# A change to a kernel

A Trainium2 kernel in raw Bass. Each change is traced through the code before it is run; then its result is given, and at the end why.

## The inputs

The reference program's inputs, by name, type and shape:

~~~text
L0_attn_x: float32 [16, 512, 256]
L0_attn_qkv_w: float32 [256, 768]
L0_attn_qkv_b: float32 [768]
L0_attn_rq_w: float32 [256, 64]
L0_attn_rq_b: float32 [64]
L0_attn_rkv_w: float32 [256, 128]
L0_attn_rkv_b: float32 [128]
L0_attn_rout_w: float32 [64, 256]
L0_attn_rout_b: float32 [256]
L0_attn_out_w: float32 [256, 256]
L0_attn_out_b: float32 [256]
L0_attn_gl_w: float32 [16, 1]
L0_attn_gr_w: float32 [16, 1]
L0_ffn_gate_w: float32 [8, 256]
L0_ffn_w_gate: float32 [8, 256, 352]
L0_ffn_w_up: float32 [8, 256, 352]
L0_ffn_w_down: float32 [8, 352, 256]
L0_ffn_sw_gate: float32 [256, 704]
L0_ffn_sw_up: float32 [256, 704]
L0_ffn_sw_down: float32 [704, 256]
~~~

## The kernel

This version passes the check below. Parts that the changes do not touch are left out, as marked.

~~~python
import concourse.bass as bass
from concourse import mybir
from contextlib import ExitStack
from math import prod
class Steps:
    def __init__(self, sem, per, before=0):
        self.sem, self.per, self.before, self.at, self.done = sem, per, before, 0, None
    def begin(self, seq):
        self.seq, self.at = seq, 0
    def next(self):
        self.at += 1
        return self.sem, self.before + self.seq * self.per + self.at
# ... lines 13 to 49 left out
class Rounds:
# ... lines 51 to 61 left out
    def count(self, seq, name, past):
        b, k = self.where[name]
        n = seq + self.stage[name]
        return sum(self.present(r, b) for r in range(n)) + self.present(n, b, k + past)
# ... lines 66 to 71 left out
def sandwich_kernel(nc, x, qkv_w, qkv_b, rq_w, rq_b, rkv_w, rkv_b, rout_w, rout_b, out_w, out_b, gl_w, gr_w,
                    gate_w, w_gate, w_up, w_down, sw_gate, sw_up, sw_down, out):
    f32, f32r, i32 = mybir.dt.float32, mybir.dt.float32r, mybir.dt.int32
    ALU, ACT, AX = mybir.AluOpType, mybir.ActivationFunctionType, mybir.AxisListType
    P = 128
    SEQS, S, D = x.shape
    T = S // P
    C = D // P
    HEADS, HD = 16, D // 16
    G, HG = 4, 4
    PAD = P // HG
    WIN = 2 * P
    LAT, LH = 64, 4
    LC = S // LAT
    DA = D + HEADS
    E, F = w_gate.shape[0], w_gate.shape[2]
    FS = sw_gate.shape[1]
    SCALE = HD ** -0.5
    HALVES, PER_HALF = 2, HEADS // 2
    PAIR = P // 2
    TERMS = 3 * HD
    SPREAD = 16 * 2 * 3 * 2
    VC = HD + 1
    UNITS, SLOTS = G * T, 4
    AHEAD, LAG = 7, 3
# ... lines 97 to 103 stand in the diff
            return ctx.enter_context(nc.semaphore(name))
        SB = ctx.enter_context(nc.psum_tensor("bank01", [P, 2, 512], f32))
        KB = ctx.enter_context(nc.psum_tensor("bank23", [P, 2, 512], f32))
        banks = [t[:, k, :] for t in (SB, KB) for k in range(2)]
        psum = banks + [ctx.enter_context(nc.psum_tensor(f"bank{b}", [P, 512], f32)) for b in range(4, 8)]
        ident = ctx.enter_context(nc.sbuf_tensor("ident", [P, P], f32))
        HALF = SEQS // 2
        TILES = SEQS * T
        REGION = SEQS * S + P
        BLOCKS = 2 * TILES + E - 1
        NBLK = BLOCKS + 1
        FCS = -(-FS // P)
        FCE = -(-F // P)
        fs = [min(P, FS - n * P) for n in range(FCS)]
        fe = [min(P, F - n * P) for n in range(FCE)]
        TOP_SCALE, TOP_EPS = 2.5, 1e-20
        CHUNKS = E * C
        R = 4
        assert NBLK % 2 == 0 and CHUNKS == SEQS
        phase = ExitStack()
# ... lines 124 to 134 left out
        table = sb("table", [1, 2, NBLK], i32)
# ... lines 136 to 140 left out
        grid_i = sb("grid_i", [1, NBLK + E], i32)
        numbers = sb("numbers", [1, NBLK + E])
        iota_i = sb("iota_i", [P, 2, E + 1], i32)
        spare_rows = sb("spare_rows", [P, E + 1], i32)
# ... lines 145 to 149 left out
        arena = sb("arena", [P, 2 * T * D + C * S])
# ... lines 151 to 160 left out
        before = sb("before", [P, P])
# ... lines 162 to 169 left out
        line = sb("line", [1, 3, NBLK])
        cum_i = sb("cum_i", [P, E], i32)
        LONG = words(ws_h, oh_all, pos_all, index_all, ws_l, table, lg_all, weight, member, counts, moved_by, grid_i, numbers,
            iota_i, spare_rows, cum, wd_l, wsd_h, wsd_l, rows_a)
# ... lines 174 to 176 left out
        wd_h = sb("wd_h", [P, FCE, E, D], f32r)
# ... lines 178 to 216 left out
        with attention:
# ... lines 218 to 312 left out
            uses = [["k0", "v0", "v2", "r1", "r2", "k1", "lT0", "xT1", "mix1", "out1"],
                    ["q0", "v1", "r0", "v3", "a2", "r3", "q1", "xT0", "mix0", "out0", "ls1"],
                    ["m1", "rkv", "a0", "a1", "m2", "a3", "rq", "m3", "lT1", "lo", "m0", "ls0"]]
            stage = {name: 1 for names in uses for name in names}
            stage.update({name: 0 for name in ("xT0", "xT1")})
            stage.update({name: 2 for name in ("m1", "m2", "m3", "lT0", "lT1", "lo")})
# ... lines 319 to 338 left out
            for c in range(C):
                rows = slice(c * P, (c + 1) * P)
                loads.append((wv_f[:, c, :, 0:HD], qkv_w[rows, 2 * D:3 * D].rearrange("p (h d) -> p h d", d=HD)))
                loads.append((wout_f[:, c, :], out_w[rows, :]))
                loads.append((wrq_f[:, c, 0:LAT], rq_w[rows, :]))
                loads.append((wrk[:, c, :], rkv_w[rows, 0:LAT]))
                loads.append((wrv[:, c, :], rkv_w[rows, LAT:2 * LAT]))
            loads.append((wrout[0:LAT, 0:D], rout_w))
            loads.append((wrout[LAT:LAT + 1, 0:D], rout_b.rearrange("(a n) -> a n", a=1)))
            loads.append((bv[:, :, 0:HD], qkv_b[2 * D:3 * D].partition_broadcast(P).rearrange("p (h d) -> p h d", d=HD)))
            loads.append((bout, out_b.partition_broadcast(P)))
            loads.append((gl[:, :], gl_w.rearrange("d a -> (d a)").partition_broadcast(P)))
            loads.append((gr[:, :], gr_w.rearrange("d a -> (d a)").partition_broadcast(P)))
            loads.append((brv[:, :], rkv_b[LAT:2 * LAT].partition_broadcast(P)))
            loads.append((brq[0:LAT, :], rq_b.rearrange("(n a) -> n a", a=1)))
            loads.append((brk[0:LAT, :], rkv_b[0:LAT].rearrange("(n a) -> n a", a=1)))
            for par in range(2):
                row = par * PAIR + TERMS
                for buf in range(2):
                    loads.append((kS[row:row + 1, buf, :, :].bitcast(f32), ones.unsqueeze(1).to_broadcast([1, HEADS // 2, S])))
# ... lines 359 to 364 stand in the diff
            stage_in, chunk_high, stage_split = sem("stage_in"), sem("chunk_high"), sem("stage_split")
            counted, table_ready, spare_ready = sem("counted"), sem("table_ready"), sem("spare_ready")
            spare_cleared, spare_zeroed = sem("spare_cleared"), sem("spare_zeroed")
            rows_in = {kind: [sem(f"rows_{kind}{u}_in") for u in range(2)] for kind in "ab"}
            scattered = {kind: [sem(f"rows_{kind}{u}_scattered") for u in range(2)] for kind in "ab"}
            xh2_ready, copied_a = sem("xh2_ready"), sem("copied_a")
            pos_ready, member_ready = sem("pos_ready"), sem("member_ready")
            h_ready, hh_ready, hl_ready = sem("h_ready"), sem("hh_ready"), sem("hl_ready")
            h_used, ys_stored = sem("h_used"), sem("ys_stored")
            step_route, step_end, step_weight = sem("step_route"), sem("step_end"), sem("step_weight")
            index_ready, exp_ready, weights_known = sem("index_ready"), sem("exp_ready"), sem("weights_known")
            small = Rounds([["xT0b", "lgb", "xT0a", "lga"], ["rkb", "xT1b", "rka", "xT1a"]],
                           {"xT0b": 0, "lgb": 0, "xT0a": 0, "lga": 0, "rkb": 1, "rka": 1, "xT1b": 0, "xT1a": 0},
                           HALF, [sem("small_full0"), sem("small_full1")], [sem("small_free0"), sem("small_free1")])
            SM = [psum[6], psum[7]]
            again = Rounds([["x0"], ["x1"]], {"x0": 0, "x1": 0}, HALF, [sem("again_full0"), sem("again_full1")],
                           [sem("again_free0"), sem("again_free1")])
            gates2 = Banks([[f"g{n}" for n in range(0, FCS, 2)], [f"g{n}" for n in range(1, FCS, 2)]],
                           [sem("gate_full0"), sem("gate_full1")], [sem("gate_free0"), sem("gate_free1")])
            ys = Banks([["y0"], ["y1"]], [h_used, h_used], [sem("ys_free0"), sem("ys_free1")])
# ... lines 385 to 438 left out
            def hidden(dve, i, n, h_f):
# ... lines 440 to 443 left out
                nc.vector.tensor_tensor(h_f[r, n % 2, :], h_f[r, n % 2, :], up[r, :], ALU.mult).then_inc(h_ready, 1)
# ... lines 445 to 505 left out
            route, ending = Steps(step_route, ROUTE_STEPS), Steps(step_end, END_STEPS)
# ... lines 507 to 510 left out
            def over_e(ap):
                return ap.unsqueeze(2).to_broadcast([P, T, E])
            def over_t(ap):
                return ap.unsqueeze(1).to_broadcast([P, T, E])
            m1, k1, m2, k2 = (rt1[:, k, :] for k in range(4))
            L, eq, key, oh1, rest, oh2, both, cpre = (rt[:, k, :, :] for k in range(8))
            def largest(dve, scores_, m, k, oh):
                step_on(dve, route, nc.vector.tensor_reduce(m, scores_, AX.X, ALU.max))
                step_on(dve, route, nc.vector.tensor_tensor(eq, scores_, over_e(m), ALU.is_equal))
                step_on(dve, route, nc.vector.tensor_tensor(key, eq, over_t(falling[:, :]), ALU.mult))
                step_on(dve, route, nc.vector.tensor_reduce(k, key, AX.X, ALU.max))
# ... lines 522 to 529 left out
            def choose_first(dve, kind, m):
# ... lines 531 to 534 left out
                step_on(dve, route, nc.vector.scalar_tensor_tensor(rest, oh1, NEG, L, ALU.mult, ALU.add))
# ... lines 536 to 543 left out
            def choose_second(dve, kind, m):
# ... lines 545 to 551 left out
                step_on(dve, route, nc.vector.tensor_tensor(both, oh1, oh2, ALU.add))
                step_on(dve, route, nc.vector.tensor_copy(cpre[:, 0, :], member[:, :]))
                for t in range(1, T):
                    step_on(dve, route, nc.vector.tensor_tensor(cpre[:, t, :], cpre[:, t - 1, :], both[:, t - 1, :], ALU.add))
                nc.vector.tensor_tensor(member[:, :], cpre[:, T - 1, :], both[:, T - 1, :], ALU.add).then_inc(member_ready, 1)
            def place(dve, kind, m):
# ... lines 558 to 561 left out
                nc.vector.tensor_tensor(eq, SM[small.bank(name)][:, 0:T * E].rearrange("p (t x) -> p t x", t=T),
                                over_t(base[:, :]), ALU.add).then_inc(small.free(name), 1)
                dve.wait_ge(*small.read(m, name))
                for k, oh in ((0, oh1), (1, oh2)):
                    step_on(dve, route, nc.vector.tensor_tensor(key, oh, eq, ALU.mult))
                    step_on(dve, route, nc.vector.tensor_reduce(pos_f[:, :, k], key, AX.X, ALU.add))
# ... lines 568 to 571 left out
            def routing_constants(dve):
                ending.begin(0)
# ... lines 574 to 576 left out
                step_on(dve, ending, nc.vector.tensor_copy(numbers[:, :], grid_i[:, :]))
                for x_ in range(E):
                    op = nc.vector.memset(base[:, x_:x_ + 1], float(x_ * REGION))
                step_on(dve, ending, op)
# ... lines 581 to 589 left out
            def shared_high_part(act, n):
                full, hi, _ = shared_pieces[n]
# ... lines 592 to 595 left out
                nc.scalar.activation(hi, full, ACT.Copy).then_inc(shared_high, 1)
            def shared_low_part(dve, n):
                full, hi, lo = shared_pieces[n]
# ... lines 599 to 601 left out
                if n == SHARED - 1:
                    zero, rest = slice(0, P // 2), slice(P // 2, P)
                    nc.vector.tensor_tensor(lo[zero, :], hi[zero, :].bitcast(f32), hi[zero, :].bitcast(f32), ALU.subtract)
                    full, hi, lo = full[rest, :], hi[rest, :], lo[rest, :]
                nc.vector.tensor_tensor(lo, full, hi.bitcast(f32), ALU.subtract).then_inc(shared_split, 1)
# ... lines 607 to 701 left out
            def _(pool_):
# ... lines 703 to 722 left out
                e.affine_select(out=from_prev[:, :], in_=from_prev[:, :], compare_op=ALU.is_ge, fill=0.0,
                                base=0, pattern=[[1, P]], channel_multiplier=-1)
                e.affine_select(out=mask_f, in_=mask_f, compare_op=ALU.is_ge, fill=NEG,
# ... lines 726 to 728 left out
                e.affine_select(out=rqT[:, :], in_=rqT[:, :], compare_op=ALU.is_ge, fill=0.0,
                                base=LAT * LC, pattern=[[1, S]], channel_multiplier=-LC)
                e.affine_select(out=rk_mask[:, :, :], in_=rk_mask[:, :, :], compare_op=ALU.is_ge, fill=0.0,
                                base=0, pattern=[[-HD, LH], [0, LAT]], channel_multiplier=1).then_inc(consts, 1)
                pool_.wait_ge(consts, 2)
                e.affine_select(out=rqT[:, :], in_=rqT[:, :], compare_op=ALU.is_ge, fill=0.0,
                                base=LC - 1 - LAT * LC, pattern=[[-1, S]], channel_multiplier=LC)
                e.affine_select(out=rk_mask[:, :, :], in_=rk_mask[:, :, :], compare_op=ALU.is_ge, fill=0.0,
# ... lines 737 to 752 left out
                def weigh_latents(i, n):
# ... lines 754 to 757 left out
                    e.tensor_tensor(part, part, r.unsqueeze(2).to_broadcast([P, 2 * LH, LAT]), ALU.mult).then_inc(lat_ready, 1)
                def latent_keys(i):
# ... lines 760 to 762 left out
                    e.tensor_tensor(rkD[0:LAT, :, :], rk_mask[0:LAT, :, :], rk_t[0:LAT, :].unsqueeze(1).to_broadcast([LAT, LH, LAT]),
                                    ALU.mult).then_inc(keys_ready, 1)
                def latent_values(i):
                    if i > 0:
                        pool_.wait_ge(*front.filled(i - 1, "lo"))
                    e.tensor_tensor(rvD[:, :, :], rv_mask[:, :, :], rv_t[:, :].unsqueeze(1).to_broadcast([P, 2, LAT]),
                                    ALU.mult).then_inc(values_ready, 1)
                def weigh_remote(i, p):
# ... lines 771 to 774 left out
                    e.tensor_tensor(remote, remote, gate_s[:, 0, ts, :].unsqueeze(3).to_broadcast([P, 2, HEADS, HD]), ALU.mult
                                    ).then_inc(remote_weighed, 1)
                def mix(i, p):
# ... lines 778 to 780 left out
                    e.tensor_tensor(both.rearrange("p t (n d) -> p t n d", d=HD), loc[:, 2 * p:2 * p + 2, :, 0:HD],
                                    both.rearrange("p t (n d) -> p t n d", d=HD), ALU.add).then_inc(mixed_ready, 1)
                def constants():
# ... lines 784 to 790 left out
                    e.iota(iota_i[:, 0, :], pattern=[[REGION, E + 1]], base=0, channel_multiplier=1)
                    e.iota(iota_i[:, 1, 0:E], pattern=[[-1, E]], base=E, channel_multiplier=0)
                    e.iota(grid_i[:, 0:NBLK], pattern=[[1, NBLK]], base=0, channel_multiplier=0)
                    e.iota(grid_i[:, NBLK:], pattern=[[1, E]], base=0, channel_multiplier=0).then_inc(ffn_consts, 1)
# ... lines 795 to 821 left out
            def _(act):
# ... lines 823 to 845 left out
                def pooled(i):
# ... lines 847 to 849 left out
                    e.activation(pool2[:, :, :, :], pool[:, :, :].unsqueeze(2).to_broadcast([P, C, 2, LAT]), ACT.Copy,
# ... lines 851 to 925 left out
                def latent_out(i):
                    act.wait_ge(*front.filled(i, "lo"))
                    if i > 0:
                        act.wait_ge(*front.filled(i - 1, "r3"))
                    e.activation(latT[0:LAT, :], FB[front.bank("lo")][0:LAT, :],
                                 ACT.Copy).then_inc(front.free("lo"), 1)
# ... lines 932 to 1034 left out
            def _(dve):
# ... lines 1036 to 1040 left out
                def link(steps, op):
                    s, value = steps.next()
                    op.then_inc(s, 1)
                    dve.wait_ge(s, value)
# ... lines 1045 to 1050 left out
                for full in [wv_f[:, c, :, :] for c in range(C)] + [bv[:, :, :]]:
                    link(setup, e.tensor_tensor(wtmp, full[:, :, 0:HD], gl[:, :].unsqueeze(1).to_broadcast([P, HEADS, HD]), ALU.mult))
                    link(setup, e.tensor_reduce(full[:, :, HD], wtmp, AX.X, ALU.add))
                link(setup, e.tensor_tensor(wtmp, wrout[:, 0:D].rearrange("p (h d) -> p h d", d=HD),
                                            gr[:, :].unsqueeze(1).to_broadcast([P, HEADS, HD]), ALU.mult))
                link(setup, e.tensor_reduce(wrout[:, D:DA], wtmp, AX.X, ALU.add))
                e.tensor_reduce(center[:, 0:C], wout_f, AX.X, ALU.add)
                link(setup, e.tensor_reduce(center[:, C:C + 1], bout, AX.X, ALU.add))
                link(setup, e.tensor_scalar(center[:, :], center[:, :], 1.0 / D, None, ALU.mult))
# ... lines 1060 to 1075 left out
                for full, hi, lo in ((wv_f, wv_h, wv_l), (wrq_f, wrq_h, wrq_l), (wout_f, wout_h, wout_l)):
                    link(setup, e.tensor_copy(hi[:], full))
                    op = e.tensor_tensor(lo[:], full, hi[:].bitcast(f32), ALU.subtract)
# ... lines 1079 to 1088 left out
                def variance(steps, k):
# ... lines 1090 to 1092 left out
                    e.tensor_scalar(var[:, k, :], mv[:, k, :, 1], EPS, None, ALU.add).then_inc(var_ready[k], 1)
# ... lines 1094 to 1096 left out
                def shifts(k, i):
                    dve.wait_ge(rstd_ready[k], i + 1)
                    e.scalar_tensor_tensor(shift[:, k // 2, :], mv[:, k, :, 0], -1.0, rstd[:, k, :], ALU.mult, ALU.mult
                                           ).then_inc(shift_known[k // 2], 1)
                def maxima(i, u):
# ... lines 1102 to 1105 left out
                    else:
                        dve.wait_ge(score_full, UNITS * i + u + 1)
                        e.copy_predicated(out=own, mask=from_prev[:, :].bitcast(i32).unsqueeze(1).to_broadcast([P, HG, P]), data=prev
                                          ).then_inc(score_merged, 1)
                        dve.wait_ge(score_merged, MERGED * i + g * (T - 1) + b)
                    e.tensor_reduce(row_max[:, g, :, b], own, AX.X, ALU.max).then_inc(score_free, 1)
                def latents_a(i, n):
                    lat_a[n].begin(i)
                    name = f"ls{n}"
                    if n == 0 and (i > 0):
                        dve.wait_ge(*front.filled(i - 1, "lo"))
                    dve.wait_ge(*front.filled(i, name))
                    m = lat_s[:, 0, 2 * n:2 * n + 2, :]
                    link(lat_a[n], e.tensor_reduce(m, FB[front.bank(name)][:, :].rearrange("p (t h l) -> p t h l", t=2, h=LH), AX.X, ALU.max))
                    m = m.rearrange("p t h -> p (t h)")
                    link(lat_a[n], e.tensor_scalar(m, m, NEG / 2, None, ALU.max))
                    e.tensor_tensor(lat[:, 2 * n:2 * n + 2, :, :].rearrange("p t h l -> p (t h) l"),
                                    FB[front.bank(name)][:, :].rearrange("p (a l) -> p a l", l=LAT),
                                    m.unsqueeze(2).to_broadcast([P, 2 * LH, LAT]), ALU.subtract).then_inc(front.free(name), 1)
                    lat_a[n].end()
                def latents_sum(i):
# ... lines 1127 to 1130 left out
                    link(lat_b, e.tensor_reduce(s, flat, AX.X, ALU.add))
# ... lines 1132 to 1136 left out
                def xT_low(i, c):
# ... lines 1138 to 1141 left out
                    op = e.tensor_reduce(pool[:, c, :], src[:, :].rearrange("p (l k) -> p l k", k=LC), AX.X, ALU.add)
# ... lines 1143 to 1146 left out
                def head_low(i, j, half):
                    name = "qk"[j] + str(half)
                    dve.wait_ge((qh_ready, kh_ready)[j], HALVES * i + half + 1)
                    e.scalar_tensor_tensor(qk_l[:, j, :], FB[front.bank(name)][:, :], bqk[:, j, half:half + 1],
                                           qk_h[:, j, :].bitcast(f32), ALU.add, ALU.subtract
                                           ).then_inc(front.free(name), 1)
                least, inverse, z, e_, share = (gate_s[:, k, :, :] for k in range(5))
                def gate_in(i):
# ... lines 1155 to 1160 left out
                    link(gates, e.tensor_tensor(least, loc[:, :, :, HD], inverse, ALU.mult))
                    e.tensor_tensor(z, rem[:, :, D:DA], least, ALU.add).then_inc(z_ready, 1)
                def gate_out(i):
                    dve.wait_ge(sig_exp, i + 1)
                    link(gates, e.tensor_scalar(least, e_, 1.0, None, ALU.add))
                    link(gates, e.reciprocal(share, least))
                    e.tensor_tensor(inverse, inverse, share, ALU.mult)
                    e.tensor_scalar(least, share, -1.0, 1.0, ALU.mult, ALU.add).then_inc(gate_known, 1)
                    dve.wait_ge(gate_known, i + 1)
                    gates.end()
                def gate_mix(i, p):
                    ts = slice(2 * p, 2 * p + 2)
                    local = loc[:, ts, :, 0:HD]
                    e.tensor_tensor(local, local, inverse[:, ts, :].unsqueeze(3).to_broadcast([P, 2, HEADS, HD]), ALU.mult
# ... lines 1175 to 1190 left out
                def residual_add(i, ts):
# ... lines 1192 to 1194 left out
                    for t in ts:
                        op = e.scalar_tensor_tensor(x_res[:, t, :], att[:, t, :], rstd[:, 1, t:t + 1], x_res[:, t, :], ALU.mult, ALU.add)
# ... lines 1197 to 1304 left out
            def _(pe):
# ... lines 1306 to 1310 left out
                def window(i, buf, u):
# ... lines 1312 to 1315 left out
                    if b == 0:
                        for par in range(2):
                            own = SB[:, par, :].rearrange("p (t w) -> p t w", t=2)[:, :, P:WIN]
                            e.matmul(own, ident_r[:, :], mask_first[:, :].unsqueeze(1).to_broadcast([P, 2, P]),
                                     start=True, stop=False, skip_group_check=True)
                    lo, w = (P, P) if b == 0 else (0, WIN)
                    k0 = max(b - 1, 0) * P
                    for hh in range(2):
                        for par in range(2):
                            rows, tile = slice(par * PAIR, par * PAIR + TERMS), 2 * g + hh
                            op = e.matmul(SB[:, par, hh * WIN + lo:(hh + 1) * WIN], qS[rows, buf, tile, b * P:(b + 1) * P],
# ... lines 1327 to 1376 left out
                def latent_values(i):
                    pe.wait_ge(values_ready, i + 1)
                    pe.wait_ge(*front.drained(i, "lo"))
                    for hp in range(2):
                        pe.wait_ge(*front.read(i, f"lT{hp}"))
                        part = slice(hp * LAT // 2, (hp + 1) * LAT // 2)
                        op = e.matmul(FB[front.bank("lo")][part, :], rvD[:, hp, part], latpT[:, hp, :], start=True, stop=True)
                    op.then_inc(front.full("lo"), 1)
# ... lines 1385 to 1439 left out
                def remote(i, t):
                    name = f"r{t}"
                    if t == 0:
                        pe.wait_ge(*front.read(i, "lo"))
# ... lines 1444 to 1565 left out
        with ffn:
# ... lines 1567 to 1569 left out
            blk_stored = [sem("blk_stored0"), sem("blk_stored1")]
            bx_full, bx_high, bx_low = sem("bx_full"), sem("bx_high"), sem("bx_low")
            bg_full, bg_silu, bh_ready = sem("bg_full"), sem("bg_silu"), sem("bh_ready")
            bt_full, bt_high, bt_low = sem("bt_full"), sem("bt_high"), sem("bt_low")
            by_full, by_read = sem("by_full"), sem("by_read")
            down_high, down_low = sem("down_high"), sem("down_low")
            shared = ExitStack()
            with shared:
                zeros = arena[:, 2 * T * D + C * S - D:2 * T * D + C * S]
                work, row = (arena[0:1, k * NBLK * E:(k + 1) * NBLK * E].rearrange("a (b x) -> a b x", x=E) for k in range(2))
                assert 2 * NBLK * E <= 2 * T * D + C * S - D
                @block.sync
                def _(sp):
                    def expert_chunk(k):
                        if k >= CHUNKS:
                            return
                        reached(sp, stage_split, k)
                        x_, c = k // C, k % C
                        for j, w in ((0, w_gate), (1, w_up)):
                            sp.dma_start(chunk_in[:, j * F:(j + 1) * F], w[x_, c * P:(c + 1) * P, :]).then_inc(stage_in, 16)
# ... lines 1590 to 1596 stand in the diff
                    expert_chunk(0)
                    load_rows(sp, "b", 2)
                    sp.wait_ge(shared_split, SHARED)
                    for n in range(FCE):
                        sp.dma_start(wd_f[0:fe[n], n, :, :], w_down[:, n * P:n * P + fe[n], :].rearrange("e p d -> p e d")
                                     ).then_inc(down_in, 16)
                    for m in range(HALF):
                        expert_chunk(2 * m + 1)
                        if m > 0:
                            load_rows(sp, "b", m + 2)
                            expert_chunk(2 * m + 2)
                        load_rows(sp, "a", m + 2)
                        if m == 0:
                            expert_chunk(2)
                        if m == HALF - 1:
                            clear_spare_rows()
                        for name in ("y0", "y1"):
                            sp.wait_ge(*ys.read(m, name))
                        sp.dma_start(ys_dram[m].rearrange("(t p) d -> p t d", p=P), y_sb[:, :, :]).then_inc(ys_stored, 16)
                @block.gpsimd
                def _(gp):
                    e = nc.gpsimd
                    def scatter(kind, m):
                        gp.wait_ge(pos_ready, item_of(kind, m) + 1)
                        slot = 2 * (m % 2) + (0 if kind == "b" else 1)
                        for t in range(T):
                            for k in range(2):
                                e.indirect_dma_start(out=xg_dram, out_offset=bass.IndirectOffsetOnAxis(ap=pos[:, slot, t, k:k + 1], axis=0),
                                                     in_=items[kind][:, m % 2, t, :], in_offset=None).then_inc(scattered[kind][m % 2], 16)
                    def split_chunk(k):
                        hi, lo = (w[:, k, :, :].rearrange("p k f -> p (k f)") for w in (wgu_h, wgu_l))
                        gp.wait_ge(stage_in, 32 * (k + 1))
                        e.tensor_copy(hi, chunk_in[:, :]).then_inc(chunk_high, 1)
                        gp.wait_ge(chunk_high, k + 1)
                        e.tensor_tensor(lo, chunk_in[:, :], hi.bitcast(f32), ALU.subtract).then_inc(stage_split, 1)
                    for m in range(HALF):
# ... lines 1633 to 1638 left out
                        split_chunk(2 * m + 1)
                        if m == HALF - 1:
                            gp.wait_ge(*small.filled(HALF - 1, "lga"))
                            e.memset(zeros, 0.0).then_inc(spare_cleared, 1)
                        if m > 0:
                            scatter("a", m)
                @block.scalar
                def _(act):
                    def result(m):
                        reached(act, ys_stored, 16 * m)
                        for n in range(2):
                            shared_result(act, m, n, lambda n: y_sb[:, 2 * n:2 * n + 2, :].rearrange("p t d -> p (t d)"))
                    for m in range(HALF):
                        if m > 0:
                            hidden_high(act, m, 0, h_f, h_h)
                            result(m - 1)
                        for n in range(1, FCS):
                            if m > 0 or n > 4:
                                first_chunk(act, m, n)
# ... lines 1658 to 1663 stand in the diff
                    def link(steps, op):
                        s, value = steps.next()
                        op.then_inc(s, 1)
                        dve.wait_ge(s, value)
                    def expert_blocks():
                        dve.wait_ge(counted, 1)
                        link(ending, e.tensor_copy(counts[:, :], SM[0][:, 0:E]))
                        link(ending, e.tensor_tensor(base_p[:, 0:E], base_p[:, 0:E], counts[:, :], ALU.add))
                        e.tensor_copy(spare_rows[:, :], base_p[:, :]).then_inc(spare_ready, 1)
                        nb, ca, cb, excl = (cum[:, k, :] for k in range(4))
                        link(ending, e.tensor_scalar(cum_i[:, :], counts[:, :], float(P - 1), None, ALU.add))
                        link(ending, e.tensor_scalar(cum_i[:, :], cum_i[:, :], P.bit_length() - 1, None, ALU.logical_shift_right))
                        link(ending, e.tensor_copy(nb, cum_i[:, :]))
                        src, dst = nb, ca
                        for d in (1, 2, 4):
                            link(ending, e.tensor_copy(dst[:, 0:d], src[:, 0:d]))
                            link(ending, e.tensor_tensor(dst[:, d:E], src[:, d:E], src[:, 0:E - d], ALU.add))
                            src, dst = dst, (cb if dst is ca else ca)
                        incl = src
                        link(ending, e.tensor_tensor(excl, incl, nb, ALU.subtract))
                        link(ending, e.scalar_tensor_tensor(excl, excl, -float(P), base[:, :], ALU.mult, ALU.add))
                        rise = nb
# ... lines 1686 to 1710 stand in the diff
                            dve.wait_ge(stored, 32 * SEQS)
                        if m > 0:
                            hidden(dve, m, 0, h_f)
                            hidden_low(dve, m, 0, h_f, h_h, h_l)
                            hidden(dve, m, 1, h_f)
                            place(dve, "b", m)
                            take_logits(dve, "a", m)
                            hidden_low(dve, m, 1, h_f, h_h, h_l)
                            hidden(dve, m, 2, h_f)
                            choose_first(dve, "a", m)
                            if m == HALF - 1:
                                choose_second(dve, "a", m)
                            hidden_low(dve, m, 2, h_f, h_h, h_l)
                            hidden(dve, m, 3, h_f)
                            if m < HALF - 1:
                                choose_second(dve, "a", m)
                            hidden_low(dve, m, 3, h_f, h_h, h_l)
                        place(dve, "a", m)
                        hidden(dve, m, 4, h_f)
# ... lines 1730 to 1784 left out
            with experts:
# ... lines 1786 to 1789 left out
                def first_part_over(eng):
                    eng.wait_ge(ys_stored, 16 * HALF)
                    for kind in "ab":
                        for u in range(2):
                            eng.wait_ge(scattered[kind][u], 16 * 2 * T * (HALF // 2))
                    eng.wait_ge(spare_zeroed, 16 * (E + 1))
                    eng.wait_ge(table_ready, 1)
                @block.sync
                def _(sp):
                    first_part_over(sp)
                    def load(b, n):
                        row = sp.value_load(table[0:1, 0, bass.ds(b, 1)], min_val=0, max_val=E * REGION)
                        sp.dma_start(bx[:, n, :], xg_dram[bass.ds(row, P), :]).then_inc(blk_loaded[n], 16)
                    def store(b, n):
                        sp.wait_ge(by_read, b + 1)
                        sp.dma_start(yg_dram[bass.ds(b * P, P), :], b_y[:, n, :]).then_inc(blk_stored[n], 16)
                    for b in range(4):
                        load(b, b)
                    sp.dma_start(rows_a[:, 0, :, :], xn2_dram[HALF].rearrange("(t p) d -> p t d", p=P)).then_inc(rows_in["a"][0], 16)
                    def load_next(b, n):
                        sp.wait_ge(bx_full, b - 3)
# ... lines 1811 to 1816 stand in the diff
                            store(4 * j + n, n % 2)
                    sp.wait_ge(weights_known, 1)
                    sp.dma_start(rows_a[:, 1, :, :], xn2_dram[HALF + 1].rearrange("(t p) d -> p t d", p=P)).then_inc(rows_in["a"][1], 16)
                    for b in range(NBLK - 8, NBLK):
                        if b + 6 < NBLK:
                            load_next(b + 6, (b + 6) % 4)
                        store(b, b % 2)
                @block.scalar
                def _(act):
                    e = nc.scalar
                    first_part_over(act)
                    e.activation(probs, lg_all[:, :, :], ACT.Exp).then_inc(exp_ready, 1)
                    def rows_high(b, u):
                        act.wait_ge(bx_full, b + 1)
                        e.activation(bxT_h[:, u, :, :].rearrange("p c n -> p (c n)"), psum[6 + u][:, 0:D], ACT.Copy).then_inc(bx_high, 1)
                    def gate(b, u):
                        act.wait_ge(bg_full, b + 1)
                        e.activation(b_h[:, u, :], psum[u][:, 0:F], ACT.Silu).then_inc(bg_silu, 1)
                    def hidden_turned(b, u):
                        act.wait_ge(bt_full, b + 1)
                        e.activation(bhT_h[:, u, 0:FULL, :].rearrange("p n k -> p (n k)"), psum[4][:, 0:FULL * P], ACT.Copy)
                        e.activation(bhT_h[0:REST, u, FULL, :], psum[4][0:REST, FULL * P:(FULL + 1) * P], ACT.Copy).then_inc(bt_high, 1)
                    def result(b, u, j):
                        act.wait_ge(by_full, b + 1)
                        if not isinstance(b, int) or b >= 2:
                            act.wait_ge(blk_stored[u], 16 * j)
# ... lines 1843 to 1848 stand in the diff
                    def step(b, u, j=None):
                        if not isinstance(b, int) or b < NBLK:
                            gate(b, u)
                        if not isinstance(b, int) or b + 2 < NBLK:
                            rows_high(b + 2, u)
                        if not isinstance(b, int) or 1 <= b <= NBLK:
                            hidden_turned(b - 1, 1 - u)
                        if not isinstance(b, int) or b >= 2:
                            result(b - 2, u, b // 2 - 1 if isinstance(b, int) else j)
                    for b in range(4):
                        step(b, b % 2)
                    with act.Fori(1, NBLK // 2 - 2) as j:
                        for u in range(2):
                            step(2 * j + u + 2, u, j)
                    for b in range(NBLK - 2, NBLK + 1):
                        step(b, b % 2)
                    again_high(act, 0)
                    step(NBLK + 1, 1)
                @block.vector
                def _(dve):
# ... lines 1869 to 1874 left out
                    def gated_hidden(b, u):
                        dve.wait_ge(bg_silu, b + 1)
                        e.tensor_tensor(b_h[:, u, :], b_h[:, u, :], psum[2 + u][:, 0:F], ALU.mult).then_inc(bh_ready, 1)
# ... lines 1878 to 1889 left out
                    def step(b, u):
                        if not isinstance(b, int) or b < NBLK:
                            gated_hidden(b, u)
                        if not isinstance(b, int) or b + 2 < NBLK:
                            rows_low(b + 2, u)
                        if not isinstance(b, int) or 1 <= b <= NBLK:
                            hidden_low(b - 1, 1 - u)
                    prepare = Steps(step_weight, WEIGHT_STEPS)
                    def link(op):
                        s, value = prepare.next()
                        op.then_inc(s, 1)
                        dve.wait_ge(s, value)
                    z, p1, p2, s_ = (z_sum[:, k, :] for k in range(4))
                    def move_rows(k):
                        link(e.tensor_tensor(picked, oh_all[:, k, :, :], moved_by[:, :].unsqueeze(1).to_broadcast([P, TILES, E]), ALU.mult))
                        link(e.tensor_reduce(moved, picked, AX.X, ALU.add))
                        op = e.tensor_tensor(index_all[:, :, k], pos_all[:, :, k], moved, ALU.add)
# ... lines 1907 to 1910 left out
                    def sum_of_probs():
                        link(e.tensor_reduce(z, probs, AX.X, ALU.add))
                        link(e.reciprocal(s_, z))
                    def chosen_prob(k):
                        p_ = (p1, p2)[k]
                        link(e.tensor_tensor(picked, probs, oh_all[:, k, :, :], ALU.mult))
                        link(e.tensor_reduce(p_, picked, AX.X, ALU.add))
                        link(e.tensor_tensor(p_, p_, s_, ALU.mult))
                    def scale_weights():
                        link(e.scalar_tensor_tensor(z, p1, TOP_EPS, p2, ALU.add, ALU.add))
                        link(e.reciprocal(s_, z))
                        for k, p_ in ((0, p1), (1, p2)):
                            op = e.scalar_tensor_tensor(weight[:, k, :], p_, TOP_SCALE, s_, ALU.mult, ALU.mult)
# ... lines 1924 to 1941 left out
                    with dve.Fori(0, (NBLK - 2 - AHEAD_OF_LOOP) // 2) as j:
                        for u in range(2):
                            step(2 * j + u + AHEAD_OF_LOOP, u)
                    for b in range(NBLK - 2, NBLK + 1):
# ... lines 1946 to 1948 left out
                def _(pe):
                    e = nc.tensor
                    first_part_over(pe)
                    def expert_of(b):
                        return pe.value_load(table[0:1, 1, bass.ds(b, 1)], min_val=0, max_val=E - 1)
# ... lines 1954 to 1961 left out
                    def block_gate_up(b, u, x_):
# ... lines 1963 to 1965 left out
                        for c in range(C):
                            for k in range(2):
                                wh, wl = (w[:, bass.ds(x_ * C + c, 1), k, :].rearrange("p a f -> p (a f)") for w in (wgu_h, wgu_l))
# ... lines 1969 to 1981 left out
                    def down(b, u, x_):
# ... lines 1983 to 1985 left out
                        for n in range(FCE):
                            wh, wl = (w[0:fe[n], n, bass.ds(x_, 1), :].rearrange("p a d -> p (a d)") for w in (wd_h, wd_l))
# ... lines 1988 to 1992 left out
                    def step(b, u, m, j=None, chosen=None):
# ... lines 1994 to 1998 left out
                        else:
                            this = expert_of(b) if b < NBLK else None
                            earlier = expert_of(b - 2) if b >= 2 else None
                        if always or b < NBLK:
                            block_gate_up(b, u, this)
                        if always:
                            if m - 2 not in chosen:
                                chosen[m - 2] = expert_of(b - 2)
                            elif m < 5:
                                chosen[m + 1] = expert_of(b + 1)
                            earlier = chosen[m - 2]
                        if always or b + 2 < NBLK:
                            turn_rows(b + 2, u, (m + 2) % 4, (b + 2) // 4 if j is None else j + (m + 2) // 4)
                        if always or 1 <= b <= NBLK:
                            turn_hidden(b - 1, 1 - u)
                        if always or b >= 2:
                            down(b - 2, u, earlier)
                    turn_rows(0, 0, 0, 0)
                    turn_rows(1, 1, 1, 0)
# ... lines 2018 to 2023 stand in the diff
                            step(4 * j + m, m % 2, m, j, chosen)
                    for b in range(NBLK - 2, NBLK + 2):
                        if b == NBLK:
                            pe.wait_ge(bx_low, NBLK)
                            again_turn(pe, 0)
                        step(b, b % 2, b)
            PAIRS = SEQS // 2
            DIRECT = SEQS - 1
            fin_loaded = [sem(f"fin_loaded{u}") for u in range(R)]
            gathered = [sem(f"gathered{u}") for u in range(R)]
            summed = sem("summed")
            shift_ready, scaled = sem("shift_ready"), sem("scaled")
            out_stored, step_last = [sem(f"out_stored{u}") for u in range(R)], sem("step_last")
            last = ExitStack()
            with last:
                def sb(name, shape, dt=f32):
                    return last.enter_context(nc.sbuf_tensor(name, shape, dt))
                def second_part_over(eng):
                    for n in range(2):
                        eng.wait_ge(blk_stored[n], 16 * (NBLK // 2))
# ... lines 2044 to 2078 left out
                def _(gp):
# ... lines 2080 to 2083 left out
                    def gather(p, v_):
# ... lines 2085 to 2089 left out
                        for t in range(T):
                            for k in range(2):
                                e.indirect_dma_start(out=f_y[:, u, k, t, :], out_offset=None, in_=yg_dram,
                                                     in_offset=bass.IndirectOffsetOnAxis(ap=index_all[:, T * s + t, k:k + 1], axis=0)
                                                     ).then_inc(gathered[u], 16)
                    def add_to_output(p):
                        for s in (2 * p, 2 * p + 1):
                            u = slot_of(s)
                            gp.wait_ge(scaled, s + 1)
                            gp.dma_start(out[s].rearrange("(t p) d -> p t d", p=P), f_ys[:, u, :, :], accum_op=ALU.add
# ... lines 2100 to 2149 left out
                def _(dve):
                    e = nc.vector
                    steps = Steps(step_last, LAST_STEPS)
                    def link(steps, op):
                        s, value = steps.next()
                        op.then_inc(s, 1)
                        dve.wait_ge(s, value)
# ... lines 2157 to 2161 left out
                    def add_expert(p, v_, k, part):
# ... lines 2163 to 2173 left out
                        for t in part:
                            op = e.scalar_tensor_tensor(f_ys[:, u, t, :], f_y[:, u, k, t, :], weight[:, k, T * s + t:T * s + t + 1],
                                                        f_ys[:, u, t, :], ALU.mult, ALU.add)
# ... lines 2177 to 2184 left out
                    def norm(p):
# ... lines 2186 to 2191 left out
                        link(steps, e.tensor_scalar(v, f_mv[:, :, :, 1], EPS, None, ALU.add))
                        link(steps, e.tensor_scalar(w.bitcast(i32), v.bitcast(i32), 1, None, ALU.logical_shift_right))
                        link(steps, e.tensor_scalar(y.bitcast(i32), w.bitcast(i32), -1, RSQRT_SEED, ALU.mult, ALU.add))
                        for _ in range(3):
                            link(steps, e.tensor_tensor(w, y, y, ALU.mult))
                            link(steps, e.scalar_tensor_tensor(w, w, -0.5, v, ALU.mult, ALU.mult))
                            link(steps, e.scalar_tensor_tensor(y, w, 1.5, y, ALU.add, ALU.mult))
                        e.scalar_tensor_tensor(f_shift[:, :, :], f_mv[:, :, :, 0], -1.0, y, ALU.mult, ALU.mult).then_inc(shift_ready, 1)
# ... lines 2200 to 2243 left out
                def _(pe):
# ... lines 2245 to 2248 left out
                    pe.wait_ge(bh_ready, NBLK)
                    for q in range(HALF):
# ... lines 2251 to 2255 left out
                        for n in range(FCS):
# ... lines 2257 to 2260 left out
                            if q == 0 and n == 0:
                                pe.wait_ge(bt_low, NBLK)
                                pe.wait_ge(by_read, NBLK)
# ... lines 2264 to 2286 left out
~~~

## The check

Each version is built for the chip and then run in the instruction-level simulator with its race detector on. The run must end, and the outputs must be finite and agree with the reference within bounds. A version can fail by a data race, a semaphore race, a deadlock, NaN or inf, wrong values, a read of memory that it has not written, or a refusal by the build. The simulator fills memory that was never written with NaN and refuses most reads of bytes that still belong to an earlier tile.

## Change 1, to the kernel above

~~~diff
--- before.py
+++ after.py
@@ -97,7 +97,7 @@
     EPS, NEG, TINY = 1e-5, -1e30, 1e-30
     RSQRT_SEED = 0x5F3759DF
     SETUP_STEPS, NORM_STEPS, TAIL_STEPS, RESIDUAL_STEPS = 20, 2, 5, 4
-    ROUTE_STEPS, END_STEPS, WEIGHT_STEPS, LAST_STEPS = 20, 25, 15, 17
+    ROUTE_STEPS, END_STEPS, WEIGHT_STEPS, LAST_STEPS = 20, 34, 15, 17
     xn2_dram = nc.dram_tensor("xn2_scratch", (SEQS, S, D), f32, kind="Internal").ap()
     with ExitStack() as ctx:
         def sem(name):
@@ -359,6 +359,7 @@
             xg_dram = nc.dram_tensor("xg_scratch", (E * REGION + P, D), f32, kind="Internal").ap()
             yg_dram = nc.dram_tensor("yg_scratch", ((BLOCKS + 1) * P, D), f32, kind="Internal").ap()
             ys_dram = nc.dram_tensor("ys_scratch", (SEQS, S, D), f32, kind="Internal").ap()
+            FIRST_BLOCKS = 8
             ffn_zeroed, ffn_consts, down_in = sem("ffn_zeroed"), sem("ffn_consts"), sem("down_in")
             router_in, shared_high, shared_split = sem("router_in"), sem("shared_high"), sem("shared_split")
             piece_in = [sem("pieces_gate_up_in"), sem("pieces_down_in")]
@@ -1590,7 +1591,7 @@
                     def clear_spare_rows():
                         sp.wait_ge(spare_cleared, 1)
                         sp.wait_ge(spare_ready, 1)
-                        for x_ in range(E):
+                        for x_ in range(E // 2):
                             row = sp.value_load(spare_rows[0:1, x_:x_ + 1], min_val=0, max_val=E * REGION)
                             sp.dma_start(xg_dram[bass.ds(row, P), :], zeros).then_inc(spare_zeroed, 16)
                         sp.dma_start(xg_dram[E * REGION:E * REGION + P, :], zeros).then_inc(spare_zeroed, 16)
@@ -1658,6 +1659,11 @@
                         if m + 1 < HALF:
                             gate_silu(act, m + 1, 0, h_f)
                     result(HALF - 1)
+                    act.wait_ge(spare_cleared, 1)
+                    act.wait_ge(spare_ready, 1)
+                    for x_ in range(E // 2, E):
+                        row = act.value_load(spare_rows[0:1, x_:x_ + 1], min_val=0, max_val=E * REGION)
+                        act.dma_start(xg_dram[bass.ds(row, P), :], zeros).then_inc(spare_zeroed, 16)
                 @block.vector
                 def _(dve):
                     e = nc.vector
@@ -1686,25 +1692,29 @@
                         e.memset(rise[:, E - 1:E], 0.0)
                         e.tensor_tensor(rise[:, 0:E - 1], excl[:, 1:E], excl[:, 0:E - 1], ALU.subtract)
                         link(ending, e.tensor_scalar(moved_by[:, :], excl, -1.0, None, ALU.mult))
-                        def per_block(ap):
-                            return ap[0:1, :].unsqueeze(1).to_broadcast([1, NBLK, E])
                         for u in range(2):
                             dve.wait_ge(scattered["b"][u], 16 * 2 * T * (HALF // 2))
                         dve.wait_ge(*small.filled(HALF - 1, "lga"))
-                        blk = numbers[:, 0:NBLK].unsqueeze(2).to_broadcast([1, NBLK, E])
-                        eb, ok, rb = (line[:, k, :] for k in range(3))
-                        link(ending, e.tensor_tensor(work, blk, per_block(incl), ALU.is_ge))
-                        e.tensor_reduce(eb, work, AX.X, ALU.add)
-                        link(ending, e.tensor_tensor(row, work, per_block(rise), ALU.mult))
-                        link(ending, e.tensor_reduce(rb, row, AX.X, ALU.add))
-                        link(ending, e.scalar_tensor_tensor(rb, numbers[:, 0:NBLK], float(P), rb, ALU.mult, ALU.add))
-                        link(ending, e.tensor_scalar(rb, rb, excl[0:1, 0:1], None, ALU.add))
-                        link(ending, e.tensor_scalar(ok, eb, float(E), None, ALU.is_ge))
-                        link(ending, e.scalar_tensor_tensor(rb, ok, float(2 * E * REGION), rb, ALU.mult, ALU.add))
-                        link(ending, e.tensor_scalar(rb, rb, float(E * REGION), None, ALU.min))
-                        link(ending, e.scalar_tensor_tensor(eb, ok, -float(E), eb, ALU.mult, ALU.add))
-                        e.tensor_copy(table[:, 0, :], rb)
-                        e.tensor_copy(table[:, 1, :], eb).then_inc(table_ready, 1)
+                        def rows_and_experts(lo, hi):
+                            n = hi - lo
+                            at_ = numbers[:, lo:hi]
+                            blk = at_.unsqueeze(2).to_broadcast([1, n, E])
+                            past, step_ = work[:, lo:hi, :], row[:, lo:hi, :]
+                            eb, ok, rb = (line[:, k, lo:hi] for k in range(3))
+                            link(ending, e.tensor_tensor(past, blk, incl[0:1, :].unsqueeze(1).to_broadcast([1, n, E]), ALU.is_ge))
+                            e.tensor_reduce(eb, past, AX.X, ALU.add)
+                            link(ending, e.tensor_tensor(step_, past, rise[0:1, :].unsqueeze(1).to_broadcast([1, n, E]), ALU.mult))
+                            link(ending, e.tensor_reduce(rb, step_, AX.X, ALU.add))
+                            link(ending, e.scalar_tensor_tensor(rb, at_, float(P), rb, ALU.mult, ALU.add))
+                            link(ending, e.tensor_scalar(rb, rb, excl[0:1, 0:1], None, ALU.add))
+                            link(ending, e.tensor_scalar(ok, eb, float(E), None, ALU.is_ge))
+                            link(ending, e.scalar_tensor_tensor(rb, ok, float(2 * E * REGION), rb, ALU.mult, ALU.add))
+                            link(ending, e.tensor_scalar(rb, rb, float(E * REGION), None, ALU.min))
+                            link(ending, e.scalar_tensor_tensor(eb, ok, -float(E), eb, ALU.mult, ALU.add))
+                            e.tensor_copy(table[:, 0, lo:hi], rb)
+                            e.tensor_copy(table[:, 1, lo:hi], eb).then_inc(table_ready, 1)
+                        rows_and_experts(0, FIRST_BLOCKS)
+                        rows_and_experts(FIRST_BLOCKS, NBLK)
                         ending.end()
                     for m in range(HALF):
                         if m == 1:
@@ -1811,6 +1821,7 @@
                         load(b, n)
                     load_next(4, 0)
                     load_next(5, 1)
+                    sp.wait_ge(table_ready, 2)
                     with sp.Fori(0, (NBLK - 8) // 4) as j:
                         for n in range(4):
                             load_next(4 * j + n + 6, (n + 2) % 4)
@@ -1843,6 +1854,7 @@
                         e.activation(b_y[:, u, :], psum[5][:, 0:D], ACT.Copy).then_inc(by_read, 1)
                     rows_high(0, 0)
                     rows_high(1, 1)
+                    act.wait_ge(table_ready, 2)
                     act.wait_ge(down_in, 16 * FCE)
                     for n in range(FCE):
                         e.activation(wd_h[0:fe[n], n, :, :], wd_f[0:fe[n], n, :, :], ACT.Copy).then_inc(down_high, 1)
@@ -2018,6 +2030,7 @@
                     step(0, 0, 0)
                     step(1, 1, 1)
                     pe.wait_ge(down_low, FCE)
+                    pe.wait_ge(table_ready, 2)
                     with pe.Fori(0, NBLK // 4 - 1) as j:
                         chosen = {}
                         for m in range(2, 6):
~~~

### Trace

1. Hunks in order.
- `END_STEPS` goes from 25 to 34, for `Steps` object `ending` and semaphore `step_end`.
- `FIRST_BLOCKS = 8` is added.
- `clear_spare_rows` on sync keeps `range(E // 2)` plus the tail block; DRAM `xg_dram`, semaphore `spare_zeroed`.
- Scalar gains the other spare clears after `result(HALF - 1)`, with waits on `spare_cleared` and `spare_ready`, reading `spare_rows` and `zeros`.
- Vector's table code becomes `rows_and_experts(lo, hi)`, called for 0..8 and 8..NBLK; `work`, `row`, `line`, `table`, `table_ready` (now two increments).
- Sync, scalar and tensor each gain `wait_ge(table_ready, 2)`.

2. Step count. `d in (1, 2, 4)` over width `E` goes with E = 8. In `expert_blocks`, the linked operations before the table are: counts, `base_p` (2), `cum_i` twice (4), `nb` (5), two for each of three scan distances (11), `excl` twice (13), `moved_by` (14). The old table code links `work`, `row`, `rb` reduce, `rb` multiply-add, `rb` plus `excl`, `ok`, `rb`, `rb` min, `eb`: 9, giving 23. `routing_constants` shows two `step_on` calls on `ending`, giving 25, the old constant. The new code runs the nine twice: 25 + 9 = 34, which agrees. `ending.next()` gives `before + 0 + at`, so the values stay consecutive, each awaited before the next.

3. Spare clears by count. Sync issues x_ = 0..3 and the tail: 5 DMAs, 80. Scalar issues x_ = 4..7: 4 DMAs, 64. The sum is 144 = 16 * (E + 1), which `first_part_over` awaits. Could increments from two queues satisfy the wait early? The wait is for the complete total, so all nine must have landed in full, in any order. The DMA page's warning about two DMAs sharing one semaphore concerns intermediate values; none is printed as awaited here.

4. Spare clears by address. Regions start at `x_ * REGION`, REGION = SEQS*S + P. The spare row start is base plus count. Count is at most SEQS*S per expert, as the two choices of a token are distinct experts, so 128 rows fit in the region. Scatters write positions below the count, and the two queues' blocks lie in different regions. No bytes are shared. `zeros` is the last D words of `arena`; `work` and `row` lie below by the assert. Vector therefore writes nothing that scalar's DMAs read.

5. Operands of the new scalar code. `spare_rows` is written by vector with `.then_inc(spare_ready, 1)`, and scalar waits for 1 before `value_load`. `zeros` is written by GpSimd with `spare_cleared`, also awaited. The Trainium skill's DMA page makes a plain DMA issued from ACT an HWDGE DMA, so the instruction is legal. A [128, D] copy has few descriptors. Scalar meets `first_part_over` only afterwards.

6. Deadlock question: does anything that gives `spare_ready` need scalar work after this point? The clears stand after all scalar work of the block, with `result(HALF - 1)` done. `spare_cleared` needs the `lga` filling and `split_chunk(2*HALF-1)`; `stage_in` for it comes from sync's `expert_chunk(2 * m + 1)`, issued before sync's clear. Sync needs only its own waits for `ys`. No wait in the first part is for scalar's clears, so no cycle appears. The waits for 2 on `table_ready` depend only on vector's second call, whose inputs were all awaited before the first.

7. Table arithmetic. For lo = 0, hi = 8: `past` is [1, 8, E], `at_` is `numbers[:, 0:8]`, which holds 0..7. For lo = 8, `numbers[:, 8:NBLK]` holds 8..NBLK-1 and `numbers` was filled from `grid_i`. The slices keep global block numbers, so `rb` = 128 * block + rises + `excl[0]` is unchanged. `eb` is reduced over experts as before, and `ok`, the min and the subtraction of E are unchanged. `incl`, `rise` and `excl` are not overwritten between calls: `rise` is `nb`, and each call writes only `past`, `step_`, `line` and `table`.

8. Same-engine hazards on vector. The unlinked reduce into `eb` reads `past`; the following linked multiply also only reads `past`. `eb` is next read three linked operations later, by `ok`. Between the calls, the unlinked copies read `line` columns 0..7 and write `table` columns 0..7, while the second call writes columns from 8 on. The increment stands on the second copy; vector's queue is strict FIFO, as for the old pair. In the second call the same pattern holds.

9. Sync's reads of the table. After `first_part_over` (value 1), `load(b, b)` reads columns 0..3, then `load_next(4, 0)` and `load_next(5, 1)` read 4 and 5. All are below 8. Loop trip 0 reads columns 6, 7, 8, 9, after the new wait for 2. A middle trip and the tail up to NBLK-1 are also behind it. The two increments come from one engine in order, so value 1 can mean only the first call.

10. Tensor's reads. `step(0, 0, 0)` reads expert 0, and `step(1, 1, 1)` reads expert 1; b-2 is negative for both. The loop starts at block 2 and runs behind `wait_ge(table_ready, 2)`. With `chosen`, `expert_of(b + 1)` and `expert_of(b - 2)` are in it too. The final blocks follow. `turn_rows(0..)` needs no table value.

11. Memory reused by the next part. Before, `table_ready` at 1 also meant vector had finished with `work`, `row` and `line`. Now value 1 opens `first_part_over` while the second call may still write them. `line` is absent from `LONG`, and `arena` is a buffer of the first part, so their bytes may be taken over. Which early writes exist? Sync's `bx` slots and `rows_a`; scalar's `probs` and `bxT_h`; all precede value 2. `rows_a`, `numbers`, `cum` and `table` are in `LONG`. Scalar's `wd_h` writes come after its new wait for 2, although scalar never reads the table; that covers `wd_h` and also `b_h`, `bhT_h` and `b_y` written by scalar.

12. The addresses of `bx`, `bxT_h` and `probs`, and the place where `expert_blocks()` is called, are in left-out lines. If the call precedes vector's last `hidden` work, `ys_stored` at 16 * HALF orders everything anyway; if it is last, an overlap of `bx` with partition 0 of `work` would race. The printed lines do not show such an overlap. PSUM is not involved: the second call reads no bank, and `SM[0]` was read before value 1.

13. Weighing. Counts, columns, totals and waits all agree. The riskiest new access is the early start of sync's `bx` loads and scalar's `bxT_h` and `probs` writes beside vector's second call; the printed lines give no shared bytes, and the `wait_ge(table_ready, 2)` ahead of the `wd_h` writes closes that overlay. For table reads, the wait before `sp.Fori` closes column 8 onward. The forecast is a pass, with a data race over reused memory as the remaining danger.

Verdict before the run: it passes the check (chance of passing: 71 in 100).

### Result

The version passed the check.

## Why change 1 passed

A near version failed with a data race:

~~~text
RaceCondition: Single-core race (core 0)
WRITE(wd_h) without proper synchronization with prior op READ(arena) which is DVE instruction #2087, but this WRITE is only synchronized with DVE instructions through #2084.
Prior Instruction I-18243 : DVE TensorTensor out=[dt.float32@arena_set+1152:[[3072, 1], [1, 1024]]] in=[dt.float32@arena_set+64:[[3072, 1], [1, 1024]], dt.float32@cum_set:[[32, 1], [0, 128], [1, 8]]] op=AluOpType.mult  update:S[step_end]++1
Current Instruction I-20160 : ACT Activation wait:S[down_in]>=48 out=[dt.float32r@wd_h_set:[[6144, 128], [1, 2048]]] in=[dt.float32@wd_l_set:[[6144, 128], [1, 2048]], 0, 1, 0] func=ActivationFunctionType.Copy  update:S[down_high]++1
~~~

From that version to this one:

~~~diff
--- before.py
+++ after.py
@@ -1855,4 +1855,5 @@
                     rows_high(0, 0)
                     rows_high(1, 1)
+                    act.wait_ge(table_ready, 2)
                     act.wait_ge(down_in, 16 * FCE)
                     for n in range(FCE):
~~~

The change could most easily break where memory is reused, not where the table is read. `table_ready` used to be raised once, after vector's last use of `work` and `row`, which are views of partition 0 of `arena`. Now `rows_and_experts(0, FIRST_BLOCKS)` raises it to 1. `first_part_over` accepts that value while `rows_and_experts(FIRST_BLOCKS, NBLK)` is still using `arena`.

The near version lacked only scalar's `act.wait_ge(table_ready, 2)`. Its message names the second call's multiply. The input starts at word 64 = 8 * 8 and holds 1024 = 128 * 8 elements, so it covers blocks 8 to 135. The output starts at 1152 = 136 * 8 + 64, which is in `row`. The conflicting write is scalar's copy into `wd_h`, whose bytes overlap `arena`.

Scalar was ordered only through DVE #2084, likely the copy that gives the first increment. After it come the compare, the reduce and the multiply, #2087. `down_in` at 48 counts three loads, which sync issues after `shared_split`, so it does not order vector's second call.

The old kernel was protected by its single late increment. Here value 2 follows the second call. The deciding rule, that a write must be ordered after an earlier read of the same bytes, comes from the message. A chip run of either version: not run.

The trace in hindsight. The forecast was right. Step 11 decided it: it saw that value 1 no longer frees the old buffers and named the wait before the `wd_h` writes.

Step 8 is false in "`eb` is next read three linked operations later, by `ok`": four linked operations stand between, and `ok` is the fifth. Step 6 is false in "Sync needs only its own waits for `ys`": `clear_spare_rows` also waits on `spare_cleared` and `spare_ready`.

Step 12 rested on left-out addresses and call order. The message shows that `ys_stored` did not order the second call before scalar. The pass settles, for the simulator, that the early `bx`, `bxT_h` and `probs` writes do not race with it. The counts of 25, 34 and 144 hold when recounted.

To carry over. When one completion signal is split so that consumers can start early, check every engine that passes the first value for writes into the producer's scratch memory, including an engine that never reads the produced data.
